# A change to a kernel

A Trainium2 kernel in Tile. Each change is traced through the code before it is run; then its result is given, and at the end why.

## The inputs

The reference program's inputs, by name, type and shape:

~~~text
x: float32 [4, 256, 256]
ctx_512: float32 [4, 64, 64]
g_xattn: float32 [4]
g_ffn: float32 [4]
L0_xattn_Wq: float32 [2048, 256]
L0_xattn_w_kc_q: float32 [16, 128, 192]
L0_xattn_w_kc_kv: float32 [16, 128, 64]
L0_xattn_W_qr: float32 [16, 192, 64]
L0_xattn_W_kr: float32 [16, 64, 64]
L0_xattn_Wo: float32 [256, 2048]
L0_ffn_gate_w: float32 [16, 256]
L0_ffn_gate_b: float32 [16]
L0_ffn_w1: float32 [16, 176, 256]
L0_ffn_b1: float32 [16, 176]
L0_ffn_w2: float32 [16, 256, 176]
L0_ffn_b2: float32 [16, 256]
L0_ffn_w3: float32 [16, 176, 256]
L0_ffn_b3: float32 [16, 176]
L0_ffn_ws1: float32 [352, 256]
L0_ffn_bs1: float32 [352]
L0_ffn_ws2: float32 [256, 352]
L0_ffn_bs2: float32 [256]
L0_ffn_ws3: float32 [352, 256]
L0_ffn_bs3: float32 [352]
L1_xattn_Wq: float32 [2048, 256]
L1_xattn_w_kc_q: float32 [16, 128, 192]
L1_xattn_w_kc_kv: float32 [16, 128, 64]
L1_xattn_W_qr: float32 [16, 192, 64]
L1_xattn_W_kr: float32 [16, 64, 64]
L1_xattn_Wo: float32 [256, 2048]
L1_ffn_w1: float32 [1024, 256]
L1_ffn_b1: float32 [1024]
L1_ffn_w2: float32 [256, 1024]
L1_ffn_b2: float32 [256]
L2_xattn_Wq: float32 [256, 256]
L2_xattn_Wkv_expand: float32 [512, 64]
L2_xattn_Wout: float32 [256, 256]
L2_ffn_weight: float32 [256, 256]
L2_ffn_bias: float32 [256]
L3_xattn_Wq: float32 [256, 256]
L3_xattn_Wkv_expand: float32 [512, 64]
L3_xattn_Wout: float32 [256, 256]
L3_ffn_gate_w: float32 [256, 8]
L3_ffn_w_gate_up: float32 [8, 256, 1024]
L3_ffn_w_down: float32 [8, 512, 256]
L3_ffn_shared_gate_up: float32 [256, 1024]
L3_ffn_shared_down: float32 [512, 256]
~~~

## The kernel

This version passes the check below. Parts that the changes do not touch are left out, as marked.

~~~python
from contextlib import ExitStack
import numpy as np
import concourse.bass as bass
import concourse.tile as tile
from concourse import mybir
from concourse.masks import make_identity
from concourse._compat import with_exitstack
F32 = mybir.dt.float32
BF16 = mybir.dt.bfloat16
F16 = mybir.dt.float16
I32 = mybir.dt.int32
U32 = mybir.dt.uint32
AF = mybir.ActivationFunctionType
ALU = mybir.AluOpType
AX = mybir.AxisListType
P = 128
B, S, D = 4, 256, 256
T = B * S
NT = T // P
TH = 512
NG = T // TH
TPG = TH // P
L, DC = 64, 64
NH, DK, CQ, CQH, R = 16, 128, 192, 96, 64
NP = NH // 2
NQ = NH // 4
EPS = 1e-5
NEG = -1e30
LOWEST = -3e38
TAKEN = 3e38
ROUND = 12582912.0
# ... lines 32 to 36 left out
def _blocks(experts, keep):
    return (T * keep + experts * (P - 1)) // P
NB0, NB3 = _blocks(E0, K0), _blocks(E3, K3)
SURE0, SURE3 = 55, 20
HOT0, HOT3 = 3, 1
W0U = 4 * F0
W0, W3 = W0U + 2 * D, 4 * F3 + 4 * D
BIG = E3 * W3
X0W = E0 * W0
HALF = 16384
EARLY3 = 4
HIDDEN = EARLY3 * W3
C_SLOTS = 3
FIXED = 2 * DC + 8 + 2 * E0 + E0 + 8 + 2 * E3 + 4 + NB0 + 8 + 2 * NT + 1 + L + 2 + 1
FIXED16 = P + NB0 + P + E0 * E0
@with_exitstack
def tile_flamingo(ctx: ExitStack, tc: tile.TileContext, a: dict, out: bass.AP):
    nc = tc.nc
    const = ctx.enter_context(tc.tile_pool(name="const", bufs=1))
    sb = ctx.enter_context(tc.tile_pool(name="sb", bufs=2))
    dram = ctx.enter_context(tc.tile_pool(name="dram", bufs=1, space=bass.MemoryType.DRAM))
    psum = ctx.enter_context(tc.tile_pool(name="psum", bufs=2, space=bass.MemoryType.PSUM))
    def ps_mm():
        return psum.tile([P, 512], F32, tag="mm", name="mm", bufs=4)
    def ps_wide():
        return psum.tile([P, 2, 512], F32, tag="wide", name="wide", bufs=2)
    def t4(shape, name, dtype=F32):
        return sb.tile(shape, dtype, tag="t4", name=name, bufs=6)
    def region(tag, cols, name):
        return sb.tile([P, cols], F32, tag=tag, name=name, bufs=1)
    class Carver:
        def __init__(self, *regions):
            self.left = list(regions)
        def __call__(self, shape, dtype=F32):
            n = int(np.prod(shape[1:]))
            words = n if dtype in (F32, I32) else (n + 1) // 2
# ... lines 73 to 82 left out
    def small(shape, name, bufs=3):
        return sb.tile(shape, F32, tag=name, name=name, bufs=bufs)
    kept: dict = {}
    copies = [0]
    def evacuate(dst, src):
        copies[0] += 1
        if copies[0] % 2:
            nc.scalar.copy(dst, src)
        else:
            nc.vector.tensor_copy(dst, src)
    stream = const.tile([P, NT, D], F32, tag="x", name="x")
    x = [stream[:, t, :] for t in range(NT)]
    big = const.tile([P, BIG], F32, tag="big", name="big")
    def load_x(t, engine):
        engine.dma_start(out=x[t], in_=a["x"][t * P : (t + 1) * P, :])
    for t in range(TPG):
        load_x(t, nc.scalar if t % 2 else nc.sync)
    ident = const.tile([P, P], F32, tag="ident", name="ident")
    make_identity(nc, ident)
    ones = const.tile([P, P], F32, tag="ones", name="ones")
    nc.gpsimd.memset(ones, 1.0)
    eps = const.tile([P, 1], F32, tag="eps", name="eps")
    nc.gpsimd.memset(eps, EPS)
    def output_bias(name, src):
        c = const.tile([P, D], F32, tag="b2", name=name)
        nc.gpsimd.dma_start(out=c[: src.shape[0]], in_=src)
        return c
    fixed = const.tile([P, FIXED], F32, tag="fixed", name="fixed")
    fixed16 = const.tile([P, FIXED16], F16, tag="fixed16", name="fixed16")
    left, left16 = [fixed], [fixed16]
    def take(n, pieces=left):
        cut, pieces[0] = pieces[0][:, :n], pieces[0][:, n:]
        return cut
# ... lines 116 to 122 left out
    block = take(NB0)
# ... lines 124 to 129 left out
    place = take(P, left16)
    block16 = take(NB0, left16)
    before = take(P, left16)
    upto = take(E0 * E0, left16).rearrange("p (e f) -> p e f", e=E0)
    ones16 = const.tile([P, P], F16, tag="ones16", name="ones16")
    causal16 = const.tile([P, L], BF16, tag="causal16", name="causal16")
    ident16 = const.tile([P, P], BF16, tag="ident16", name="ident16")
    bias_0 = const.tile([96, 2 * F0], BF16, tag="bias_0", name="bias_0")
    shared_is = const.tile([96, 2], BF16, tag="shared_is", name="shared_is")
    bd_k = const.tile([P, B, P], F32, tag="bd_k", name="bd_k")
    ctxT = const.tile([DC, B, 2, L], F32, tag="ctxT", name="ctxT")
    tg = const.tile([P, 8], F32, tag="tg", name="tg")
    def whole(src, parts=P):
        def load(w):
            nc.sync.dma_start(out=w[:parts, : src.shape[1]], in_=src)
        return load
    def halves(src, n):
        def load(w):
            nc.sync.dma_start(
                out=w[:, : n * src.shape[1]].rearrange("p (c f) -> p c f", c=n),
                in_=src.rearrange("(c p) f -> p c f", p=P),
            )
        return load
    def head_attention(layer, quant):
        def load(w):
            nc.sync.dma_start(out=w[:, :1024], in_=a[f"L{layer}_q_out"])
            nc.sync.dma_start(out=w[:DC, 1024:1536], in_=a[f"L{layer}_kv"])
            if quant:
                nc.sync.dma_start(
                    out=w[:, 1536:2048].rearrange("p (c d) -> p c d", c=2),
                    in_=a["L2_weight"].rearrange("(c p) d -> p c d", p=P),
                )
        return load
# ... lines 163 to 172 left out
    at = [0, 0]
    def issue(upto=C_SLOTS):
        while at[0] < len(loads) and at[0] - at[1] < upto:
            name, load = loads[at[0]]
            w = sb.tile([P, 2048], F32, tag="C", name=f"w_{name}", bufs=C_SLOTS)
            load(w)
            loaded[name] = w
            at[0] += 1
    def used(name):
        del loaded[name]
        at[1] += 1
        issue()
    def load_experts0(lo, hi):
        w = big[:, lo * W0 : hi * W0].rearrange("p (e n) -> p e n", n=W0)
        for name, parts, at, n in (("w13", P, 0, W0U), ("w2", FC0, W0U, 2 * D)):
            nc.sync.dma_start(
                out=w[:parts, :, at : at + n],
                in_=a[f"L0_{name}"][:, lo * n : hi * n].rearrange("p (e n) -> p e n", n=n),
            )
    def load_experts3(lo, hi, after=None):
        for e in range(lo, hi):
            w = big[:, e * W3 : (e + 1) * W3]
            for name, at, n in (("w_gate_up", 0, 2), ("w_down", 4 * F3, 4)):
# ... lines 196 to 200 left out
                if after is not None:
                    tc.add_manual_dep(
# ... lines 203 to 223 left out
    context = sb.tile([P, 512], F32, tag="low", name="context", bufs=1)
    ctx2, kvr = (context[:, i * B * DC : (i + 1) * B * DC].rearrange("p (b d) -> p b d", b=B) for i in range(2))
    nc.sync.dma_start(out=ctx2.rearrange("p b d -> p (b d)"), in_=a["ctx"])
    b2_0 = const.tile([P, D], F32, tag="b2", name="b2_0")[:X0]
    nc.sync.dma_start(out=b2_0, in_=a["L0_b2"])
    def prepare():
        work = t4([P, 1024], "work")
# ... lines 231 to 236 left out
        for lo, hi in ((0, hd), (hd, 0)):
# ... lines 238 to 245 left out
        ps = ps_mm()
# ... lines 247 to 250 left out
        ps = ps_mm()
# ... lines 252 to 255 left out
        bias_t = sb.tile([P, 512], F32, tag="low", name="bias_t", bufs=1)[:96, : 2 * F0]
# ... lines 257 to 276 left out
    sums0 = [dram.tile([T + P, D], F32, tag=f"sums0{i}", name=f"sums0{i}") for i in range(2)]
    sums3 = [dram.tile([T + P, D], F32, tag="sums3", name="sums3")]
    def zeroed(rows, zeros):
        nc.sync.dma_start(out=rows.rearrange("(p r) d -> p (r d)", p=P), in_=zeros[:, : rows.shape[0] * D // P])
    def tiled(rows, layer):
        order = "(p t) d -> p t d" if layer == 0 else "(t p) d -> p t d"
        return rows[:T].rearrange(order, t=NT)
    def keep_rows(sums, layer):
        for t in range(NT):
            nc.sync.dma_start(out=tiled(sums, layer)[:, t, :], in_=x[t])
    def layernorm(g):
# ... lines 288 to 295 left out
        xn = []
        for i in range(TPG):
            n = sb.tile([P, D], F32, tag="xn", name="xn", bufs=6)
# ... lines 299 to 303 left out
    def transposed(tiles, dtype=F32):
        xT = sb.tile([P, 2, TH], dtype, tag="xT", name="xT", bufs=2)
        for c in range(2):
            ps = ps_mm()
            for i, n in enumerate(tiles):
                nc.tensor.transpose(ps[:, i * P : (i + 1) * P], n[:, c * P : (c + 1) * P], ident)
            evacuate(xT[:, c, :], ps)
        return xT
    def normalised():
        out = []
        for g in range(NG):
            xn = layernorm(g)
            out.append((transposed(xn), xn))
        return out
    def mm2(ps, w, xT):
        for c in range(2):
            nc.tensor.matmul(ps, w(c), xT[:, c, :], start=(c == 0), stop=(c == 1))
    def exponentials(e, src):
        groups, n = e.shape[1], e.shape[2]
        mx = sb.tile([P, 16], F32, tag="mx", name="mx", bufs=3)[:, :groups]
        nc.vector.tensor_reduce(mx, src, AX.X, ALU.max)
        nc.vector.tensor_tensor(e, src, mx.unsqueeze(2).to_broadcast([P, groups, n]), ALU.subtract)
        nc.scalar.activation(e, e, AF.Exp)
    def weights(e):
        groups, n = e.shape[1], e.shape[2]
        sm = sb.tile([P, 16], F32, tag="sm", name="sm", bufs=3)[:, :groups]
        nc.vector.tensor_reduce(sm, e, AX.X, ALU.add)
        nc.vector.reciprocal(sm, sm)
        nc.gpsimd.tensor_tensor(e, e, sm.unsqueeze(2).to_broadcast([P, groups, n]), ALU.mult)
    def softmax_inplace(e, src):
        exponentials(e, src)
        weights(e)
    def transposed_pairs(e):
        aT = t4([P, NP, P], "attnT")
        ev = e.rearrange("p h l -> p (h l)")
        for half in range(2):
            ps = ps_mm()
            for i in range(4):
                pr = half * 4 + i
                nc.tensor.transpose(ps[:, i * P : (i + 1) * P], ev[:, pr * P : (pr + 1) * P], ident)
            nc.scalar.copy(aT[:, half * 4 : half * 4 + 4, :].rearrange("p i t -> p (i t)"), ps)
        return aT
    def gated_add(t, ps, gate):
        nc.vector.scalar_tensor_tensor(x[t], ps, gate, x[t], ALU.mult, ALU.add)
    def in_flight(scores, attend, gate):
        made, outs = {}, {}
        for i in range(NT + 3):
            if i < NT:
                made[i] = scores(i)
            if i >= 3:
                gated_add(i - 3, outs.pop(i - 3)[:, :D], gate)
            if 1 <= i <= NT:
                weights(made[i - 1])
            if 2 <= i < NT + 2:
                outs[i - 2] = attend(i - 2, made.pop(i - 2))
    def in_turn(n, first, second):
        pending = None
        for i in range(n):
            made = first(i)
            if pending is not None:
                second(i - 1, pending)
            pending = made
        second(n - 1, pending)
    def fold_scores0():
        wqk = region("wqk", 2048, "wqk0")
        wide = wqk[:, :1024].rearrange("p (f i s d) -> p f i s d", f=NQ, i=2, s=2)
        rest = wqk[:, 1024:1536].rearrange("p (f s d) -> p f s d", f=NQ, s=2)
# ... lines 371 to 441 left out
    def fold_output(w_kv, parts):
        wvo = sb.tile([P, NP, D], F32, tag="wvo", name="wvo", bufs=1)
# ... lines 444 to 465 left out
    def at_once(steps):
        while True:
            try:
                next(steps)
            except StopIteration as end:
                return end.value
    def streamed(name, cols, n):
        return [
            lambda i=i: (loaded[f"{name}{i}"][:, :cols], n, lambda: used(f"{name}{i}")) for i in range(2)
        ]
    def latents():
        t = big[:, HALF:].rearrange("p (g r t) -> p g r t", g=NG, r=NP)
        return [t[:, g] for g in range(NG)]
    def latent_attend(qcT, wvo, gate, swapped=False):
        vos: dict = {}
        def values(b):
            v = region(("wqk", "weff")[b % 2], 2048, "vo").rearrange("p (q j o) -> p q j o", q=4, j=2)
            for r in range(2):
                pss = [ps_mm() for _ in range(2)]
                for a_ in range(2):
                    for j, ps in enumerate(pss):
                        rows = slice(j * DC, (j + 1) * DC)
                        nc.tensor.matmul(
                            ps[a_ * L : (a_ + 1) * L, :],
                            bd_k[rows, b, j * L : (j + 1) * L],
                            wvo[rows, 4 * r + a_ : 4 * r + a_ + 3 : 2, :],
                            start=True,
                            stop=True,
                        )
                for j, ps in enumerate(pss):
                    evacuate(v[:, 2 * r : 2 * r + 2, (1 - j) if swapped and b >= B // 2 else j, :], ps.rearrange("p (q o) -> p q o", q=2))
            vos[b] = v.rearrange("p q j o -> p (q j) o")
# ... lines 498 to 514 left out
        def attend(t, e):
            aT, vo = transposed_pairs(e), vos[t // 2]
            ps = ps_mm()
            for s in range(NP):
                nc.tensor.matmul(ps[:, :D], aT[:, s, :], vo[:, s, :], start=(s == 0), stop=(s == NP - 1))
            return ps
        in_flight(scores, attend, gate)
    def attention0(gate):
# ... lines 523 to 525 left out
        ring = region("weff", 2048, "rotated").rearrange("p (i s t) -> p i s t", i=2, s=2)
# ... lines 527 to 587 left out
        def finished(f, g):
            for up, ps in enumerate(sums.pop((f, g))):
                last.append(nc.scalar.copy(qcT[g][:, 2 * f + up, :], ps))
# ... lines 591 to 615 left out
        tc.add_manual_dep(
# ... lines 617 to 655 left out
        for j, ps in enumerate(pss):
# ... lines 657 to 692 left out
        for _ in ternary:
# ... lines 694 to 721 left out
    def attention23(layer, gate, kbd, vbd):
# ... lines 723 to 732 left out
        for pss in products:
            q = sb.tile([P, 2, TH], F32, tag="xT", name="qT", bufs=2)
# ... lines 735 to 737 left out
        def scores(t):
# ... lines 739 to 750 left out
            for half in range(2):
                for a in range(2):
                    rows = slice(a * L, (a + 1) * L)
                    nc.tensor.matmul(
                        ps[:, a, half * D : (half + 1) * D],
                        qT[g][rows, half, i * P : (i + 1) * P],
                        kbd[rows, half, t // 2].rearrange("p i l -> p (i l)"),
                        start=not masked,
                        stop=(half == 1 or not masked),
                    )
            e = t4([P, NH, L], "attn")
            src = ps.rearrange("p a (h l) -> p (a h) l", l=L)
            mx = small([P, NH], "mx")
            nc.vector.tensor_reduce(mx, src, AX.X, ALU.max)
            for a in range(2):
                nc.vector.tensor_tensor(
# ... lines 767 to 769 left out
                    .rearrange("p (f i) -> p f i", f=2)
                    .unsqueeze(3)
                    .to_broadcast([P, 2, 4, L]),
                    ALU.subtract,
                )
            nc.scalar.activation(e, e, AF.Exp)
            return e
        def attend(t, e):
# ... lines 778 to 789 left out
            cT = sb.tile([P, 2 * P], F32, tag="xn", name="ctxTok", bufs=6)
# ... lines 791 to 800 left out
    def keyed(layer, gate):
        if layer == 2:
            values = region("wqk", 2048, "values")
            kept[2] = keys_values(2, region("weff", 2048, "kbd2"), values[:, :1024])
            kept["values"] = values[:, 1024:]
        attention23(layer, gate, *kept.pop(layer))
        if layer == 2:
            kept[3] = keys_values(3, region("wvo", 2048, "kbd3"), kept.pop("values"))
    def chosen(xT, w, n, keep, bias, gate, extra, cut):
        lg = ps_mm()
        for t in range(NT):
            g, i = divmod(t, TPG)
            for c in range(2):
                nc.tensor.matmul(
# ... lines 815 to 822 left out
        if bias is None:
            nc.vector.tensor_copy(ranked[:, :, :n], probs)
        else:
            nc.vector.tensor_tensor(
                ranked[:, :, :n], probs, bias.unsqueeze(1).to_broadcast([P, NT, n]), ALU.add
            )
        top = cut([P, NT, 8])
# ... lines 830 to 840 left out
        cw = sb.tile([P, NT, X0], F32, tag="cw", name="cw", bufs=1)[:, :, : n + extra]
        if extra:
            nc.gpsimd.memset(cw[:, :, n:], 1.0)
        nc.vector.tensor_tensor(cw[:, :, :n], mask, probs, ALU.mult)
        if bias is None:
            total = small([P, NT], "total", 1)
            nc.vector.tensor_reduce(total, top[:, :, :keep], AX.X, ALU.add)
            nc.vector.reciprocal(total, total)
            nc.vector.tensor_tensor(
                cw[:, :, :n], cw[:, :, :n], total.unsqueeze(2).to_broadcast([P, NT, n]), ALU.mult
            )
        gated = cut([P, NT, n])
        nc.vector.tensor_scalar(gated, cw[:, :, :n], gate, None, ALU.mult)
        yield
        return cw, gated, mask
    def placed(mask, n, keep, nb, stride, number, cut, keeping):
        order = [cut([P, NT, 8 + n]) for _ in range(2)]
        for o in order:
# ... lines 859 to 863 left out
        ps = ps_mm()
        pos_ps = ps[:, : (NT + 1) * n].rearrange("p (t e) -> p t e", e=n)
        nc.tensor.matmul(pos_ps, before, m16, start=True, stop=False)
        for j in range(1, NT + 1):
            nc.tensor.matmul(pos_ps[:, j:, :], ones16, m16[:, : NT + 1 - j, :], start=False, stop=(j == NT))
        step, at = 1, 0
        while step < n:
            a_, b_ = order[at], order[1 - at]
            nc.vector.tensor_tensor(b_[:, :, 8:], a_[:, :, 8:], a_[:, :, 8 - step : 8 - step + n], ALU.add)
            step, at = 2 * step, 1 - at
        rank = cut([P, NT, n])
        nc.vector.tensor_tensor(rank, order[at][:, :, 8:], mask, ALU.mult)
        yield
        pos = cut([P, NT + 1, n])
# ... lines 878 to 881 left out
        ends = cut([P, n])
        first = cut([P, n])
        nc.vector.tensor_tensor(
            per[:, :, :8],
            pos[:, NT, :].unsqueeze(2).to_broadcast([P, n, 8]),
            full.unsqueeze(1).to_broadcast([P, n, 8]),
            ALU.is_gt,
        )
        nc.vector.tensor_reduce(nblocks, per[:, :, :8], AX.X, ALU.add)
        nc.vector.tensor_tensor(
            per, nblocks.unsqueeze(1).to_broadcast([P, n, n]), upto[:, :n, :n], ALU.mult
        )
        nc.vector.tensor_reduce(ends, per, AX.X, ALU.add)
        nc.vector.tensor_tensor(first, ends, nblocks, ALU.subtract)
        place_of = cut([P, NT, n])
        nc.vector.scalar_tensor_tensor(
            place_of, first.unsqueeze(1).to_broadcast([P, NT, n]), float(P), pos[:, :NT, :], ALU.mult, ALU.add
        )
        yield
        dest = cut([P, keep * NT])
        rank2, place2 = (v.rearrange("p t e -> p (t e)") for v in (rank, place_of))
        for k in range(keep):
            nc.vector.scalar_tensor_tensor(own[:, k, :], rank2, float(k + 1), place2, ALU.is_equal, ALU.mult)
        nc.vector.tensor_reduce(dest, own.rearrange("p k (t e) -> p (k t) e", e=n), AX.X, ALU.add)
        blk = cut([P, keep * NT])
        off = cut([P, keep * NT])
        nc.vector.tensor_scalar(blk, dest, (1.0 - P) / 2, 1.0 / P, ALU.add, ALU.mult)
        nc.vector.tensor_scalar(blk, blk, ROUND, None, ALU.add)
        nc.vector.tensor_scalar(blk, blk, ROUND, None, ALU.subtract)
        nc.vector.scalar_tensor_tensor(off, blk, -float(P), dest, ALU.mult, ALU.add)
        yield
        hit = [cut([P, NT, P], F16) for _ in range(2)]
        val = [cut([P, NT, nb], F16) for _ in range(2)]
        ps = ps_mm()
        src = ps[:, :nb]
        for k in range(keep):
            h, v = hit[k % 2], val[k % 2]
            for t in range(NT):
                m = k * NT + t
                nc.vector.tensor_scalar(h[:, t, :], place, off[:, m : m + 1], None, ALU.is_equal)
                nc.vector.tensor_scalar(
                    v[:, t, :], block16[:, :nb], blk[:, m : m + 1], number[:, t : t + 1], ALU.is_equal, ALU.mult
                )
            for t in range(NT):
# ... lines 926 to 932 left out
            yield
        none = cut([P, nb])
        scatter = keeping([P, nb], I32)
        gather = keeping([P, nb], I32)
        nc.vector.tensor_scalar(none, src, 0.0, spare, ALU.is_equal, ALU.mult)
        nc.vector.scalar_tensor_tensor(scatter, src, -1.0, none, ALU.add, ALU.add)
        nc.vector.tensor_scalar(gather, scatter, T - 1, None, ALU.bitwise_and)
        passed = own.rearrange("p k m -> p (k m)").bitcast(F16)[:, : nb * n].rearrange("p (b e) -> p b e", e=n)
        expert = keeping([P, nb])
        offset = keeping([1, nb], I32)
        used_blocks = keeping([1, 1], I32)
        nc.vector.tensor_copy(used_blocks, ends[0:1, n - 1 : n])
        nc.vector.tensor_tensor(
            passed,
            block[:, :nb].unsqueeze(2).to_broadcast([P, nb, n]),
            ends.unsqueeze(1).to_broadcast([P, nb, n]),
            ALU.is_ge,
        )
        nc.vector.tensor_reduce(expert, passed, AX.X, ALU.add)
        nc.vector.tensor_scalar(expert, expert, n - 1.0, None, ALU.min)
        nc.vector.tensor_scalar(offset, expert[0:1], float(stride), None, ALU.mult)
        return gather, scatter, expert, offset, used_blocks
    def stored(normal, layer, n):
        xd = dram.tile([T, D + n], F32, tag=f"xd{layer}", name=f"xd{layer}")
        for g, xn in enumerate(normal):
            for i, n in enumerate(xn):
                t = g * TPG + i
                nc.sync.dma_start(out=tiled(xd, layer)[:, t, :D], in_=n)
        return xd
    def with_weights(xd, layer, gated):
        nc.sync.dma_start(out=tiled(xd, layer)[:, :, D:], in_=gated)
    class Experts:
        def __init__(self, route, xd, n, nb, stride, width, chunk, sums, w, bias, hTs, between, rows, hot, room):
            self.gather, self.scatter, self.expert, self.offset, self.used = route
            self.xd, self.experts, self.nb, self.stride = xd, n, nb, stride
            self.width, self.chunk, self.n = width, chunk, width // chunk
            self.sums, self.w, self.bias, self.hTs = sums, w, bias, hTs
            self.between = between
            self.rows, self.hot, self.room = rows, hot, room
            self.hits: dict = {}
            self.ring = [sb.tile([P, 4, D], F32, tag="xT", name="ring", bufs=2) for _ in range(2)]
            self.weight: dict = {}
            self.xs: dict = {}
            self.at: dict = {}
            self.st: dict = {}
        def fetch(self, b):
            xs = sb.tile([P, D + self.experts], F32, tag="xn", name="xs", bufs=6)
            nc.gpsimd.indirect_dma_start(
                out=xs,
                out_offset=None,
                in_=self.xd,
                in_offset=bass.IndirectOffsetOnAxis(ap=self.gather[:, b : b + 1].bitcast(U32), axis=0),
            )
            self.xs[b] = xs
        def turn(self, b):
            st = t4([P, 1024], "blk")
            ps = ps_mm()
            for c in range(2):
                nc.tensor.transpose(ps[:, c * P : (c + 1) * P], self.xs[b][:, c * P : (c + 1) * P], ident)
            nc.vector.tensor_copy(st[:, :D], ps[:, :D])
            n = self.experts
            own = small([P, E0], "own")
            w = self.weight[b] = small([P, 1], "weight", 4)
            nc.vector.scalar_tensor_tensor(
                own[:, :n],
                block[:, :n],
                self.expert[:, b : b + 1],
                self.xs.pop(b)[:, D:],
                ALU.is_equal,
                ALU.mult,
                accum_out=w,
            )
            self.st[b] = st
            self.at[b] = nc.tensor.value_load(
                self.offset[0:1, b : b + 1], min_val=0, max_val=self.stride * (self.w.shape[1] // self.stride - 1)
            )
        def up(self, b):
            st, r, n = self.st[b], self.at[b], self.width
            ps = ps_wide()
            s = st[:, D : D + n]
            if self.bias is not None:
                nc.tensor.matmul(
                    ps[:, 0, : 2 * n], self.bias[1][:, b : b + 1].to_broadcast([96, P]), self.bias[0], start=True, stop=False
                )
                for c in range(2):
# ... lines 1018 to 1024 left out
                gate, lin = ps[:, 0, :n], ps[:, 0, n : 2 * n]
            else:
                for c in range(2):
                    for k in range(2):
                        nc.tensor.matmul(
                            ps[:, k, :n],
                            st[:, c * P : (c + 1) * P],
                            self.w[:, bass.ds(r + (2 * c + k) * n, n)],
                            start=(c == 0),
                            stop=(c == 1),
                        )
                gate, lin = ps[:, 0, :n], ps[:, 1, :n]
            nc.scalar.activation(s, gate, AF.Silu)
            nc.vector.scalar_tensor_tensor(s, lin, self.weight.pop(b), s, ALU.mult, ALU.mult)
        def turn_hidden(self, b):
            st, f = self.st[b], self.chunk
            ps = ps_mm()
            for j in range(self.n):
                nc.tensor.transpose(ps[:f, j * P : (j + 1) * P], st[:, D + j * f : D + (j + 1) * f], ident)
            hT = self.hTs(st, b)
            nc.scalar.copy(hT, ps[:f, : self.n * P])
            self.st[b] = st, hT
        def down(self, b):
            (st, hT), r = self.st.pop(b), self.at.pop(b) + 4 * self.width
            ps = ps_mm()
            for j in range(self.n):
                nc.tensor.matmul(
                    ps[:, :D],
                    hT[:, j * P : (j + 1) * P],
                    self.w[: self.chunk, bass.ds(r + j * D, D)],
                    start=(j == 0),
                    stop=(j == self.n - 1),
                )
            y = t4([P, 1024], "extra")[:, :D] if b >= self.sure else self.ring[b // 4 % 2][:, b % 4, :]
            if b % 2:
                nc.vector.tensor_copy(y, ps[:, :D])
            else:
                nc.scalar.copy(y, ps[:, :D])
            if b >= self.sure - self.hot:
                self.hits[b] = self.hit(b), y
                if b >= self.sure:
                    self.add([self.hits.pop(b)])
                return
            nc.gpsimd.indirect_dma_start(
                out=self.sums[b % len(self.sums)],
                out_offset=bass.IndirectOffsetOnAxis(ap=self.scatter[:, b : b + 1].bitcast(U32), axis=0),
                in_=y,
                in_offset=None,
                compute_op=ALU.add,
            )
        def hit(self, b):
            base, step = self.rows
            row, at = small([P, 1], "row"), small([P, NT], "at")
            nc.vector.tensor_copy(row, self.scatter[:, b : b + 1])
            nc.vector.tensor_scalar(at, base, row, -1.0 / step, ALU.subtract, ALU.mult)
            h = self.room(b)
            nc.vector.tensor_tensor(
                h,
                place.unsqueeze(1).to_broadcast([P, NT, P]),
                at.unsqueeze(2).to_broadcast([P, NT, P]),
                ALU.is_equal,
            )
            return h
        def add(self, hits, done=lambda t: None):
            for t in range(0, NT, 2):
                ps = ps_mm()
                for u in range(2):
                    for i, (h, y) in enumerate(hits):
                        nc.tensor.matmul(
                            ps[:, u * D : (u + 1) * D], h[:, t + u, :], y, start=(i == 0), stop=(i == len(hits) - 1)
                        )
                two = stream[:, t : t + 2, :]
                nc.vector.tensor_tensor(two, ps.rearrange("p (u d) -> p u d", u=2), two, ALU.add)
                done(t)
        def run(self, sure, collect, done=lambda t: None):
            self.sure = sure
            self.blocks(0, sure, self.between)
            collect()
            used = nc.values_load(self.used, min_val=0, max_val=self.nb)
            with tc.If(used > sure):
                self.blocks(sure, self.nb, lambda i: None)
            self.add(list(self.hits.values()), done)
        def blocks(self, first, last, between):
            for b in range(first, min(first + 4, last)):
                self.fetch(b)
            for i in range(first, last + 2):
                if i + 4 < last:
                    self.fetch(i + 4)
                if i < last:
                    self.turn(i)
                if i >= first + 2:
                    self.turn_hidden(i - 2)
                if first < i <= last:
                    self.up(i - 1)
                if i >= first + 2:
                    self.down(i - 2)
                between(i)
    def in_three(n, first, second, third):
        for i in range(n + 2):
            for k, f in enumerate((first, second, third)):
                if 0 <= i - k < n:
                    f(i - k)
    def ffn0(gate):
        normal = normalised()
        xT = [xt for xt, _ in normal]
        xd = stored([xn for _, xn in normal], 0, E0)
        work, places = big[:, X0W : BIG - 400], Carver(big[:, BIG - 400 :])
        cut = Carver(work)
        route: list = []
        def routing():
            cw, gated, mask = yield from chosen(xT, gate0, E0, K0, gate0_b, gate, 2, cut)
            route.append(cw)
            with_weights(xd, 0, gated)
            route.append((yield from placed(mask, E0, K0, NB0, W0, number0, cut, places)))
        steps = routing()
        next(steps)
        s13 = loaded["L0_s13"][:, : 2 * W0U].rearrange("p (j c n) -> p j c n", j=2, c=2)
        s2 = loaded["L0_s2"][:FC0, :1024].rearrange("p (j f o) -> p j f o", j=2, f=2)
        held: dict = {}
        def up(t):
            g, i = divmod(t, TPG)
            ps = ps_wide()
            for j in range(2):
                nc.tensor.matmul(
                    ps[:, j, : 2 * F0], shared_is[:, j : j + 1].to_broadcast([96, P]), bias_0, start=True, stop=False
                )
            for c in range(2):
                for j in range(2):
                    nc.tensor.matmul(
                        ps[:, j, : 2 * F0], xT[g][:, c, i * P : (i + 1) * P], s13[:, j, c, :], start=False, stop=(c == 1)
                    )
            st = t4([P, 1024], "shared")
            s = st[:, : 2 * F0].rearrange("p (j f) -> p j f", j=2)
            nc.scalar.activation(s, ps[:, :, :F0], AF.Silu)
            nc.vector.tensor_tensor(s, ps[:, :, F0 : 2 * F0], s, ALU.mult)
            held[t] = st
            next(steps, None)
        def turn(t):
            ps = ps_mm()
            for j in range(4):
                nc.tensor.transpose(ps[:FC0, j * P : (j + 1) * P], held[t][:, j * FC0 : (j + 1) * FC0], ident)
            nc.scalar.copy(held[t][:FC0, 512:], ps[:FC0])
            next(steps, None)
        def down(t):
            hT = held.pop(t)[:FC0, 512:]
            ps = ps_mm()
            for j in range(4):
# ... lines 1172 to 1174 left out
            pt = ps_mm()
            nc.tensor.transpose(pt[:X0, :P], route[0][:, t, :], ident)
            cwT = sb.tile([P, D], F32, tag="xn", name="cwT", bufs=6)[:X0, :P]
            nc.scalar.copy(cwT, pt[:X0, :P])
            nc.tensor.matmul(ps[:, :D], cwT, b2_0, start=False, stop=True)
            gated_add(t, ps[:, :D], gate)
        in_three(NT, up, turn, down)
        for _ in steps:
            pass
        keep_rows(sums0[0], 0)
        placing = route[1]
        expert = placing[2]
        choice = places([96, NB0], BF16)
        nc.vector.tensor_scalar(choice, expert[:96], expert_of, None, ALU.is_equal)
        def hTs(st, b):
            return st[:FC0, 432:688]
        fold = fold1()
        ended = []
        def between(i):
            if i == 3:
                used("L0_s13")
                used("L0_s2")
            if i > 4 and i % 4 == 1 and not ended:
                try:
                    next(fold)
                except StopIteration as end:
                    ended.append(end.value)
        added = []
        def collect():
            more = [t4([P, TPG, D], "more") for _ in range(NG)]
            groups = [slice(g * TPG, (g + 1) * TPG) for g in range(NG)]
            for g in range(NG):
                nc.sync.dma_start(out=stream[:, groups[g], :], in_=tiled(sums0[0], 0)[:, groups[g], :])
            for g in range(NG):
                nc.sync.dma_start(out=more[g], in_=tiled(sums0[1], 0)[:, groups[g], :])
            for t in range(0, NT, 2):
                two, its = slice(t, t + 2), slice(t % TPG, t % TPG + 2)
                added.append(
                    nc.vector.tensor_tensor(stream[:, two, :], stream[:, two, :], more[t // TPG][:, its, :], ALU.add)
                )
        def room(b):
            if b >= SURE0:
                return t4([P, NT, P], "hit")
            return work[:, (b - SURE0 + HOT0) * 1024 :][:, :1024].rearrange("p (t q) -> p t q", t=NT)
        rows = block[:, :NT], float(NT)
        moe = Experts(
            placing, xd, E0, NB0, W0, F0, FC0, sums0, big[:, : E0 * W0], (bias_0, choice), hTs, between, rows, HOT0, room
        )
        moe.run(SURE0, collect)
        kept["fold1"] = ended[0]
        load_experts3(0, EARLY3, added[-1])
    def ffn3(gate):
        normal = normalised()
        xT = [xt for xt, _ in normal]
        xd = stored([xn for _, xn in normal], 3, E3)
        cut = Carver(*(region(tag, 2048, "scratch3") for tag in ("weff", "wqk")))
        route: list = []
        def routing():
            _, gated, mask = yield from chosen(xT, gate3, E3, K3, None, gate, 0, cut)
            with_weights(xd, 3, gated)
            route.append((yield from placed(mask, E3, K3, NB3, W3, number3, cut, cut)))
        steps = routing()
        next(steps)
        gu = loaded["L3_sgu"].rearrange("p (c k n) -> p c k n", c=2, k=2)
        dn = loaded["L3_sd"][:, :1024].rearrange("p (f o) -> p f o", f=4)
        held: dict = {}
        def up(t):
            g, i = divmod(t, TPG)
            ps = ps_wide()
            for c in range(2):
                for k in range(2):
                    nc.tensor.matmul(
                        ps[:, k, :], xT[g][:, c, i * P : (i + 1) * P], gu[:, c, k, :], start=(c == 0), stop=(c == 1)
                    )
            st = t4([P, 1024], "shared")
            s = st[:, :F3]
            nc.scalar.activation(s, ps[:, 0, :], AF.Silu)
            nc.vector.tensor_tensor(s, ps[:, 1, :], s, ALU.mult)
            held[t] = st
            next(steps, None)
        def turn(t):
            ps = ps_mm()
            for j in range(4):
                nc.tensor.transpose(ps[:, j * P : (j + 1) * P], held[t][:, j * P : (j + 1) * P], ident)
            nc.scalar.copy(held[t][:, 512:], ps)
            next(steps, None)
        def down(t):
            hT = held.pop(t)[:, 512:]
            ps = ps_mm()
            for j in range(4):
                nc.tensor.matmul(ps[:, :D], hT[:, j * P : (j + 1) * P], dn[:, j, :], start=(j == 0), stop=(j == 3))
            gated_add(t, ps[:, :D], gate)
        in_three(NT, up, turn, down)
        for _ in steps:
            pass
        used("L3_sgu")
        used("L3_sd")
        keep_rows(sums3[0], 3)
        hidden = region("wvo", 2048, "hidden3")
        def hTs(st, b):
            return hidden[:, (b % 4) * 512 : (b % 4 + 1) * 512]
        def collect():
            for t in range(NT):
                engine = nc.scalar if t % 2 else nc.sync
                engine.dma_start(out=x[t], in_=tiled(sums3[0], 3)[:, t, :])
        def done(t):
            engine = nc.scalar if t % 4 else nc.sync
            rows = slice(t * P, (t + 2) * P)
            engine.dma_start(out=out[rows].rearrange("(t p) d -> p t d", p=P), in_=stream[:, t : t + 2, :])
        hits = sb.tile([P, 2048], F32, tag="C", name="hits", bufs=C_SLOTS)
        def room(b):
            if b >= SURE3:
                return t4([P, NT, P], "hit")
            return hits[:, (b - SURE3 + HOT3) * 1024 :][:, :1024].rearrange("p (t q) -> p t q", t=NT)
        moe = Experts(
            route[0],
            xd,
            E3,
            NB3,
            W3,
            F3,
            P,
            sums3,
            big,
            None,
            hTs,
            lambda i: None,
            (full, 1.0),
            HOT3,
            room,
        )
        moe.run(SURE3, collect, done)
    def ternary(k):
        return loaded[f"L1_w{k}"][:, :1024].bitcast(BF16)
    def three_terms(terms, v, rest):
        nc.scalar.copy(terms[0], v)
        nc.gpsimd.tensor_tensor(rest, v, terms[0], ALU.subtract)
        nc.vector.tensor_copy(terms[1], rest)
        nc.vector.tensor_tensor(terms[2], rest, terms[1], ALU.subtract)
    def ternary1():
        n = D * 1024
        sums = small([P, 2], "sums", 1)
        for k in range(2):
            part = small([P, 16], "part", 2)
            for i in range(4):
                nc.vector.tensor_reduce(
                    part[:, i * 4 : (i + 1) * 4],
                    loaded[f"L1_w{k + 1}"][:, i * 512 : (i + 1) * 512].rearrange("p (a b) -> p a b", a=4),
                    AX.X,
                    ALU.add,
                    apply_absolute_value=True,
                )
                yield
            nc.vector.tensor_reduce(sums[:, k : k + 1], part, AX.X, ALU.add)
        ps = ps_mm()
        nc.tensor.matmul(ps[:, :2], ones, sums, start=True, stop=True)
        thr = small([P, 2], "thr", 1)
        nthr = small([P, 2], "nthr", 1)
        nc.vector.tensor_scalar(thr, ps[:, :2], 1.0 / n, 0.7, ALU.mult, ALU.mult)
        nc.vector.tensor_scalar(nthr, thr, -1.0, None, ALU.mult)
        for k in range(2):
            for i in range(4):
                v = loaded[f"L1_w{k + 1}"][:, i * 512 : (i + 1) * 512]
                low = sb.tile([P, 512], F32, tag="low", name="low", bufs=1)
                nc.vector.tensor_scalar(low, v, nthr[:, k : k + 1], None, ALU.is_le)
                nc.vector.scalar_tensor_tensor(
                    ternary(k + 1)[:, i * 512 : (i + 1) * 512], v, thr[:, k : k + 1], low, ALU.is_ge, ALU.subtract
                )
                yield
    def ffn1(gate):
# ... lines 1345 to 1348 left out
        def inputs(g):
            two = sb.tile([P, 2, 2, TH], BF16, tag="xT", name="xT", bufs=2)
            more = t4([P, 1024], "more")
            third = more[:, :512].bitcast(BF16).rearrange("p (c t) -> p c t", c=2)
            xn = layernorm(g)
            for c in range(2):
                ps = ps_mm()
                for i, n in enumerate(xn):
                    nc.tensor.transpose(ps[:, i * P : (i + 1) * P], n[:, c * P : (c + 1) * P], ident)
                rest = more[:, 512:]
                nc.scalar.copy(two[:, 0, c, :], ps)
                nc.vector.tensor_tensor(rest, ps, two[:, 0, c, :], ALU.subtract)
                nc.scalar.copy(two[:, 1, c, :], rest)
                nc.vector.tensor_tensor(third[:, c, :], rest, two[:, 1, c, :], ALU.subtract)
            return two[:, 0], two[:, 1], third
        xT = [inputs(0)]
        def up(g):
            for f2 in range(4):
                if g == 0 and f2 == 2:
                    xT.append(inputs(1))
                h = t4([P, 2, TH], "h")
                for j in range(2):
                    f = 2 * f2 + j
                    ps = ps_mm()
                    for k, term in enumerate(xT[g]):
                        for c in range(2):
                            nc.tensor.matmul(
# ... lines 1376 to 1384 left out
        def down(g, terms):
            for i in range(TPG):
# ... lines 1387 to 1396 left out
                y = sb.tile([P, D], F32, tag="xn", name="y", bufs=6)
                nc.vector.tensor_tensor(y, ps[:, :D], b2_1, ALU.add)
                gated_add(g * TPG + i, y, gate)
        in_turn(NG, up, down)
        used("L1_w1")
        used("L1_w2")
        load_experts3(EARLY3, E3)
    def quantised(q, v, inv):
        nc.vector.tensor_scalar(q, v, inv, ROUND, ALU.mult, ALU.add)
        nc.vector.tensor_scalar(q, q, ROUND, 127.0, ALU.subtract, ALU.min)
        nc.vector.tensor_scalar(q, q, -128.0, None, ALU.max)
    def ffn2(gate):
        bias_2 = output_bias("bias_2", a["L2_bias"].partition_broadcast(P))
        w = loaded["L2"][:, 1536:2048].rearrange("p (c d) -> p c d", c=2)
        ws = small([P, 2], "ws", 1)
        inv = small([P, 2], "wsi", 1)
        nc.vector.tensor_reduce(ws, w, AX.X, ALU.max, apply_absolute_value=True)
        nc.vector.tensor_scalar(ws, ws, 1e-8, 1.0 / 127.0, ALU.max, ALU.mult)
        nc.vector.reciprocal(inv, ws)
        wq = t4([P, 2, D], "wq")
        diag = t4([P, 2, P], "diag")
        for c in range(2):
            quantised(wq[:, c, :], w[:, c, :], inv[:, c : c + 1])
            nc.vector.tensor_scalar(diag[:, c, :], ident, ws[:, c : c + 1], None, ALU.mult)
        used("L2")
        wqT = t4([P, 2, D], "wqT", BF16)
        ps = ps_mm()
        for d in range(2):
# ... lines 1425 to 1428 left out
        evacuate(wqT.rearrange("p d o -> p (d o)"), ps)
        wsb = t4([P, D], "wsb")
        ps = ps_mm()
        nc.tensor.matmul(ps[:, :D], ones, diag.rearrange("p c o -> p (c o)"), start=True, stop=True)
        evacuate(wsb, ps[:, :D])
        for g in range(NG):
            xn = layernorm(g)
            xs = small([P, TPG], "xs")
            xi = small([P, TPG], "xi")
            for i, n in enumerate(xn):
                nc.vector.tensor_reduce(xs[:, i : i + 1], n, AX.X, ALU.max, apply_absolute_value=True)
            nc.vector.tensor_scalar(xs, xs, 1.0 / 127.0, 1e-12, ALU.mult, ALU.max)
            nc.vector.reciprocal(xi, xs)
            for i, n in enumerate(xn):
                quantised(n, n, xi[:, i : i + 1])
            xqT = transposed(xn, BF16)
            for i in range(TPG):
                ps = ps_mm()
# ... lines 1447 to 1450 left out
                y = sb.tile([P, D], F32, tag="xn", name="y", bufs=6)
                nc.vector.scalar_tensor_tensor(y, ps[:, :D], xs[:, i : i + 1], wsb, ALU.mult, ALU.mult)
                nc.vector.tensor_tensor(y, y, bias_2, ALU.add)
                gated_add(g * TPG + i, y, gate)
    steps = [
        attention0,
        ffn0,
        attention1,
        ffn1,
        lambda gate: keyed(2, gate),
        ffn2,
        lambda gate: keyed(3, gate),
        ffn3,
    ]
    for i, step in enumerate(steps):
        k = 4 * (i % 2) + i // 2
        step(tg[:, k : k + 1])
def _rope(length, dim):
    f32 = np.float32
    inv = f32(1.0) / np.power(f32(10000.0), np.arange(0, dim, 2, dtype=f32) / f32(dim))
    f = np.arange(length, dtype=f32)[:, None] * inv[None, :].astype(f32)
    return np.repeat(np.sin(f), 2, axis=-1), np.repeat(np.cos(f), 2, axis=-1)
def _halves(w):
    return w.reshape(2, P, -1).transpose(1, 0, 2).reshape(P, -1)
def _layout(i):
    a = {
        "x": i["x"].reshape(T, D),
        "ctx": np.tile(i["ctx_512"].transpose(1, 0, 2).reshape(L, -1), (2, 1)),
# ... lines 1479 to 1482 left out
    a["ropeq"] = np.stack([np.tile(ropeq[:64], (2, 1, 1, 1)), np.tile(ropeq[64:], (4, 1, 1, 1))], axis=1)
# ... lines 1484 to 1486 left out
    ropek = np.tile(np.stack([cos, sin], axis=1), (2, 1, 1))
    for n in (0, 1):
# ... lines 1489 to 1500 left out
        if n == 0:
# ... lines 1502 to 1504 left out
            a["L0_qk"] = np.concatenate([wq, kc], axis=2)
        else:
            a["L1_qr"] = w["W_qr"].reshape(NH, 2, CQH, R).transpose(2, 1, 0, 3).reshape(CQH, -1)
            kr = w["W_kr"].reshape(NP, 2, DC, R).transpose(1, 3, 0, 2).reshape(2 * R, -1)
# ... lines 1509 to 1523 left out
    a["L0_b13"] = np.tile(np.pad(np.concatenate([b1, b3], axis=1), ((0, 32 - X0), (0, 0))), (3, 1))
# ... lines 1525 to 1539 left out
def _fixed(i, ropek):
    row = np.arange(P)[:, None]
# ... lines 1542 to 1564 left out
    def beside(parts, dtype):
        parts = [p.reshape(P, -1) if p.ndim > 1 else np.tile(p, (P, 1)) for p in parts]
        return np.concatenate(parts, axis=1).astype(dtype)
    return beside(wide, np.float32), beside(narrow, np.float16)
def kernel(**inputs):
# ... lines 1570 to 1574 left out
    aps = {
        k[3:]: nc.dram_tensor(k, v.shape, mybir.dt.from_np(v.dtype), kind="ExternalInput").ap()
        for k, v in arrays.items()
    }
    out = nc.dram_tensor("out_dram", (T, D), F32, kind="ExternalOutput").ap()
# ... lines 1580 to 1584 left out
~~~

## The check

Each version is built for the chip and then run in the instruction-level simulator with its race detector on. The run must end, and the outputs must be finite and agree with the reference within bounds. A version can fail by a data race, a semaphore race, a deadlock, NaN or inf, wrong values, a read of memory that it has not written, or a refusal by the build. The simulator fills memory that was never written with NaN and refuses most reads of bytes that still belong to an earlier tile. Tile gives a tile its slot at its first write; tiles of one tag take their slots in the order in which the code first writes them, while other ready work may be reordered; a deadlock over slots is found when the kernel is built. The race detector takes semaphore waits and drains, with what follows from them, as order. Queue order serves between TensorE's matmuls and transposes, except in the row-tile case below; on another engine it does not order a compute instruction's write after an earlier compute instruction's read, whatever the distance. It also counts as data races, when nothing orders them, two engines on one PSUM bank and 32-partition quadrant, reads included; two matmuls from different row tiles of one tiling mode into one bank and quadrant; and two Pool instructions in which different Q7 cores both read or both write the same 16 partitions, the cores being counted from each operand's start partition. A wait on an engine's compute instruction covers its earlier compute instructions. Most reads of SBUF or PSUM bytes last written under another tensor's name are refused, padding included.

## Change 1, to the kernel above

~~~diff
--- before.py
+++ after.py
@@ -969,7 +969,7 @@
             self.sums, self.w, self.bias, self.hTs = sums, w, bias, hTs
             self.between = between
             self.rows, self.hot, self.room = rows, hot, room
-            self.hits: dict = {}
+            self.held: list = []
             self.ring = [sb.tile([P, 4, D], F32, tag="xT", name="ring", bufs=2) for _ in range(2)]
             self.weight: dict = {}
             self.xs: dict = {}
@@ -1055,15 +1055,22 @@
                     start=(j == 0),
                     stop=(j == self.n - 1),
                 )
-            y = t4([P, 1024], "extra")[:, :D] if b >= self.sure else self.ring[b // 4 % 2][:, b % 4, :]
+            r = min(b, self.sure) % 8
+            y = self.ring[r // 4][:, r % 4, :]
             if b % 2:
                 nc.vector.tensor_copy(y, ps[:, :D])
             else:
                 nc.scalar.copy(y, ps[:, :D])
             if b >= self.sure - self.hot:
-                self.hits[b] = self.hit(b), y
-                if b >= self.sure:
-                    self.add([self.hits.pop(b)])
+                row = small([P, 1], "row", 4)
+                nc.vector.tensor_copy(row, self.scatter[:, b : b + 1])
+                if b < self.sure:
+                    self.held.append(([self.hit(row, h, i) for h, i in self.room(b)], y))
+                else:
+                    for t in range(0, NT, TPG):
+                        low = sb.tile([P, 512], F32, tag="low", name="low", bufs=1)
+                        hit = self.hit(row, low.rearrange("p (t q) -> p t q", t=TPG), t)
+                        self.add([([hit], y)], t, t + TPG)
                 return
             nc.gpsimd.indirect_dma_start(
                 out=self.sums[b % len(self.sums)],
@@ -1072,44 +1079,43 @@
                 in_offset=None,
                 compute_op=ALU.add,
             )
-        def hit(self, b):
+        def hit(self, row, h, first):
             base, step = self.rows
-            row, at = small([P, 1], "row"), small([P, NT], "at")
-            nc.vector.tensor_copy(row, self.scatter[:, b : b + 1])
-            nc.vector.tensor_scalar(at, base, row, -1.0 / step, ALU.subtract, ALU.mult)
-            h = self.room(b)
+            n = h.shape[1]
+            at = small([P, NT], "at")
+            nc.vector.tensor_scalar(at[:, :n], base[:, first : first + n], row, -1.0 / step, ALU.subtract, ALU.mult)
             nc.vector.tensor_tensor(
                 h,
-                place.unsqueeze(1).to_broadcast([P, NT, P]),
-                at.unsqueeze(2).to_broadcast([P, NT, P]),
+                place.unsqueeze(1).to_broadcast([P, n, P]),
+                at[:, :n].unsqueeze(2).to_broadcast([P, n, P]),
                 ALU.is_equal,
             )
-            return h
-        def add(self, hits, done=lambda t: None):
-            for t in range(0, NT, 2):
+            return h, first
+        def add(self, held, lo=0, hi=NT, done=lambda t: None):
+            for t in range(lo, hi, 2):
                 ps = ps_mm()
-                for u in range(2):
-                    for i, (h, y) in enumerate(hits):
-                        nc.tensor.matmul(
-                            ps[:, u * D : (u + 1) * D], h[:, t + u, :], y, start=(i == 0), stop=(i == len(hits) - 1)
-                        )
+                for u in (t, t + 1):
+                    for i, (hits, y) in enumerate(held):
+                        h = next(h[:, u - v, :] for h, v in hits if v <= u < v + h.shape[1])
+                        at = (u - t) * D
+                        nc.tensor.matmul(ps[:, at : at + D], h, y, start=(i == 0), stop=(i == len(held) - 1))
                 two = stream[:, t : t + 2, :]
                 nc.vector.tensor_tensor(two, ps.rearrange("p (u d) -> p u d", u=2), two, ALU.add)
                 done(t)
         def run(self, sure, collect, done=lambda t: None):
             self.sure = sure
-            self.blocks(0, sure, self.between)
+            self.blocks(0, sure, self.between, 4)
             collect()
             used = nc.values_load(self.used, min_val=0, max_val=self.nb)
             with tc.If(used > sure):
-                self.blocks(sure, self.nb, lambda i: None)
-            self.add(list(self.hits.values()), done)
-        def blocks(self, first, last, between):
-            for b in range(first, min(first + 4, last)):
+                self.blocks(sure, self.nb, lambda i: None, 1)
+            self.add(self.held, done=done)
+        def blocks(self, first, last, between, ahead):
+            for b in range(first, min(first + ahead, last)):
                 self.fetch(b)
             for i in range(first, last + 2):
-                if i + 4 < last:
-                    self.fetch(i + 4)
+                if i + ahead < last:
+                    self.fetch(i + ahead)
                 if i < last:
                     self.turn(i)
                 if i >= first + 2:
@@ -1199,7 +1205,7 @@
                     next(fold)
                 except StopIteration as end:
                     ended.append(end.value)
-        added = []
+        added, hits = [], []
         def collect():
             more = [t4([P, TPG, D], "more") for _ in range(NG)]
             groups = [slice(g * TPG, (g + 1) * TPG) for g in range(NG)]
@@ -1213,9 +1219,13 @@
                     nc.vector.tensor_tensor(stream[:, two, :], stream[:, two, :], more[t // TPG][:, its, :], ALU.add)
                 )
         def room(b):
-            if b >= SURE0:
-                return t4([P, NT, P], "hit")
-            return work[:, (b - SURE0 + HOT0) * 1024 :][:, :1024].rearrange("p (t q) -> p t q", t=NT)
+            i = b - SURE0 + HOT0
+            if i < 2:
+                if not hits:
+                    hits.append(region("wqk", 2048, "hits"))
+                return [(hits[0][:, i * 1024 : (i + 1) * 1024].rearrange("p (t q) -> p t q", t=NT), 0)]
+            cuts = [sb.tile([P, D], F32, tag="xn", name="hits", bufs=6) for _ in range(0, NT, 2)]
+            return [(c.rearrange("p (t q) -> p t q", t=2), 2 * i) for i, c in enumerate(cuts)]
         rows = block[:, :NT], float(NT)
         moe = Experts(
             placing, xd, E0, NB0, W0, F0, FC0, sums0, big[:, : E0 * W0], (bias_0, choice), hTs, between, rows, HOT0, room
@@ -1283,9 +1293,8 @@
             engine.dma_start(out=out[rows].rearrange("(t p) d -> p t d", p=P), in_=stream[:, t : t + 2, :])
         hits = sb.tile([P, 2048], F32, tag="C", name="hits", bufs=C_SLOTS)
         def room(b):
-            if b >= SURE3:
-                return t4([P, NT, P], "hit")
-            return hits[:, (b - SURE3 + HOT3) * 1024 :][:, :1024].rearrange("p (t q) -> p t q", t=NT)
+            at = (b - SURE3 + HOT3) * 1024
+            return [(hits[:, at : at + 1024].rearrange("p (t q) -> p t q", t=NT), 0)]
         moe = Experts(
             route[0],
             xd,
~~~

### Trace

1. The hunks in order.
- `self.hits` dict becomes the list `self.held`.
- `down`: `y` always comes from `self.ring`, slot `min(b, self.sure) % 8`; new `row` (tag "row", bufs 4); extra blocks use tag "low" (bufs 1) in two halves.
- `hit`: takes `row`, `h`, `first`; slices `base` and `at`.
- `add`: range `lo..hi`, picks a piece per token tile `u`; PSUM tag "mm".
- `run`/`blocks`: fetch depth `ahead`, 4 outside the `If` and 1 inside; tag "xn" (bufs 6).
- `ffn0.room`: hits move from `work` (inside `big`) to a "wqk" region (bufs 1) and four "xn" tiles.
- `ffn3.room`: the same "C" tile, returned as a list.

2. Does `r` clash in `down`? The earlier `r = self.at.pop(b) + 4 * self.width` is consumed by the matmul loop before `r = min(b, self.sure) % 8` rebinds it. In `ffn0.room` the comprehension's `i` is local to the comprehension. Neither name is misread.

3. Ring slots. For b < sure, `r // 4` equals `b // 4 % 2` and `r % 4` equals `b % 4`, so the slot is unchanged.
- Layer 0, sure 55, hot 3: held blocks 52, 53, 54 use r = 4, 5, 6. Extra blocks use 55 % 8 = 7, last used by block 47, whose scatter has read it.
- Layer 3, sure 20, hot 1: held block 19 uses r = 3. Extras use 20 % 8 = 4.

No held `y` is overwritten. Each extra block's `add` is traced inside its own `down`, so the next write to slot 7 is a write after read on one tile, which Tile orders with semaphores.

4. `hit` arithmetic. `at = (base[first+j] - row) * (-1/step)`, and `h[p, j, q] = (place[q] == at[p, j])`.
- Layer 0: `base = block[:, :NT]`, step 8.
- Layer 3: `base = full`, step 1. Its layout is in `_fixed`, left out. The old code wrote `at` of width NT from it, so its width is 8 and `[first:first+4]` stays inside.
- Only `at[:, :n]` is written and only that part is read.
- `low` is 512 = 4 × 128 words, fully written by the `is_equal` on VectorE. Each "xn" cut is 256 = 2 × 128 words, also fully written.

All operands are SBUF operands on VectorE starting at partition 0.

5. `add` indexing. For block 54 the pieces start at 0, 2, 4, 6 with width 2, so u = 5 selects the piece at 4, row 1. For extras, t = 0 covers u 0..3 and t = 4 covers u 4..7. In one bank the group for u = t runs from start to stop before the group for u = t+1 starts. The Trainium skill, "PSUM — Partial Sum Buffer", states that a first matmul clears the written-bits over the bank but not the data, and that matmuls complete in program order. The finished first half therefore survives, and all 512 columns are written before the VectorE read.

6. Do the "xn" slots suffice in layer 0? In `blocks(0, 55, …, 4)` the last fetch, block 54, comes at i = 50. `turn(54)` at i = 54 pops the last `xs`. `down(54)` runs at i = 56 and takes four cuts, which stay live until the final `add`. Two slots remain.
- Inside the `If`: `fetch(55)` takes one slot. At i = 55 `fetch(56)` takes the other and `turn(55)` frees the first. At i = 56 `fetch(57)` waits only on `turn(55)`, traced earlier.
- The peak is 4 + 2 = 6, which equals bufs.
- `collect` uses "t4", not "xn".
- `fold1` is left out, so any "xn" tile it keeps cannot be seen.

On the printed lines the count fits exactly.

7. The "wqk" region in layer 0. `room(52)` is called in `down(52)` at i = 54. Its tile is first written by `hit` there and last read by the final `add`. With bufs 1, the previous "wqk" tile must be released by readers that do not depend on anything after this point.
- `between` steps `fold` at i = 5, 9, …, 53 at the latest, which is at most 13 calls before i = 54. A later call would need i = 57, and the loop ends at 56. Since `ended[0]` is read, the fold has finished by i = 53, so none of its instructions follow the new tile's first write.
- The result `kept["fold1"]` lives into `attention1`. If it sat in "wqk", the hits tile would wait on `attention1`, which waits on `add`, and that would be a cycle.
- `fold1` and `attention1` are left out, so the tag is not visible.
- The printed users of "wqk" are `fold_scores0` (layer 0 attention, finished), `values(b)` in `latent_attend` (b even), `keyed(2)` and `ffn3`. The next printed one is `values(0)` in the later attention. It comes after `add` in the code, and `add` reads nothing of it, so it only waits for the slot.
- `values` takes both "wqk" and "weff" while reading `wvo`, and `fold_output` places that under tag "wvo". The output fold is therefore not in "wqk".

The printed lines show no long-lived holder of "wqk" across i = 54.

8. Tag "low" inside the `If`. Other holders are `context` (`ctx2`, `kvr`), `bias_t` and the `low` tiles of `ternary1`. The passing code already writes `bias_t` after `context` in the single slot. The `ternary1` tiles are each read by the next instruction. If `ternary1` is traced in `attention1`, it comes after the `If` and waits only for the block's tiles.
- Inside `down(b)`: the first `low` is written, then read by four matmuls, then released. The second `low` waits on those matmuls.
- The matmuls need "mm" slots. The `ps` of `down` is already evacuated, and each `add` tile is freed by a VectorE add traced before the second `hit`.

The chain runs forward only.

9. Small tags. "row" with bufs 4 has a single allocation site and is read by at most four `hit` calls. "at" with bufs 3 is released by the following `is_equal`. Space grows by one 32-byte slot. The "wqk", "xn", "low" and "C" sizes are unchanged, and "t4" pressure falls because `extra` and `hit` are gone.

10. Removed dependences. `load_experts3(0, EARLY3, added[-1])` writes `big`. Formerly the hits lived in `work`, part of `big`, and they no longer do. Inside the `If`, reads of `self.w` remain reads of the same tile `big`, tracked as before. `gather`, `scatter` and `offset` sit in `big[:, BIG-400:]`, untouched by the diff. New: a ring tile made outside the `If` is now written inside it. Ring slots 4..6 are read after the block and slot 7 only inside it, so a skipped block leaves nothing unwritten for the final `add`.

11. Layer 3. `room(19)` gives `at = 0`, columns 0..1023 of `hits`, written before the final `add`. The scratch in "wqk" is not requested again, and no "xn" cuts are held.

12. Weighing. Indices, shapes, PSUM groups and first writes all close on printed lines. What remains is slot deadlock: "wqk" (step 7) if the unseen fold result lives there, then "xn" with no spare slot (step 6). Neither follows from the printed code. The riskiest new access is the write of the "wqk" hits tile at i = 54. It is closed, as far as printed, by `if i > 4 and i % 4 == 1 and not ended`, which finishes the fold by i = 53. The version is expected to pass, with deadlock as the main alternative.

Verdict before the run: it passes the check (chance of passing: 62 in 100).

### Result

The version deadlocked.

~~~text
DeadlockException: Deadlock detected!
Tile bias_2_6254 (needed by I-6255, InstDMACopy from kernel.py::108) is waiting for a slot of tag 'b2' of pool 'const' (bufs=1); all of that tag's slots are held by b2_1_5254.
Tile w_L3_5736 (needed by I-5737, InstDMACopy from kernel.py::155) is waiting for a slot of tag 'C' of pool 'sb' (bufs=3); all of that tag's slots are held by w_L1_w1_3426, w_L1_w2_3744, w_L2_3898.
Tile xs_4149 (needed by I-4148, BassTileConditionalBlock from kernel.py::1110) is waiting for a slot of tag 'xn' of pool 'sb' (bufs=6); only 4 of that tag's slots are held (by hits_4108, hits_4109, hits_4110, hits_4111), but this control-flow block can't start until as many are free as its body uses.
If the tiles on a line above must be live at the same time, raise bufs= for their tag or give some of them another tag.
  line 1589, in kernel: with tile.TileContext(nc) as tc:
~~~

## Trying a fix

The third line of the message is the fault. `room(54)` takes four "xn" tiles, hits_4108 to hits_4111, which live until the `add` after the `If`. Two of six slots remain, while the conditional block, which first needs xs_4149, cannot start until as many are free as its body uses. Step 6 counted two live `xs` tiles, but the wait shows the body's use exceeds two; `ahead` 1 does not cap it. The "b2" and "C" waits are likely downstream, behind later feed-forward layers. The line with `cuts` set it off. A repair must hold 1024 words across the `If` under a tag the body does not allocate. `moe.ring[0]` has exactly that: blocks 48 to 51 use it last, blocks 52 to 54 and the extras use rows of `ring[1]`.

~~~diff
--- before.py
+++ after.py
@@ -1225,6 +1225,5 @@
                     hits.append(region("wqk", 2048, "hits"))
                 return [(hits[0][:, i * 1024 : (i + 1) * 1024].rearrange("p (t q) -> p t q", t=NT), 0)]
-            cuts = [sb.tile([P, D], F32, tag="xn", name="hits", bufs=6) for _ in range(0, NT, 2)]
-            return [(c.rearrange("p (t q) -> p t q", t=2), 2 * i) for i, c in enumerate(cuts)]
+            return [(moe.ring[0].rearrange("p a (u q) -> p (a u) q", q=P), 0)]
         rows = block[:, :NT], float(NT)
         moe = Experts(
~~~

No "xn" tile is now held across the `If`, so all six slots can become free for its body, and no space is added. The hit for block 54 overwrites ring rows 0 to 3 after the scatters of blocks 48 to 51; Tile orders that write after those reads. No later layer 0 block writes those rows. The remaining risk is a second fault the deadlock hid, such as the single "low" slot inside the block. Chance of passing: 80 in 100.

The patched version passed the check.

The pass confirms that freeing "xn" cures the build's deadlock; the patched version was not run on a chip. The tile for block 54 is now one piece, written only after the scatters of blocks 48 to 51 have read the ring, so the four-piece split is given up. That a repair must use "a tag the body does not allocate" is too strong: the message also offers a larger `bufs=` for the tag, which takes more space.

## Why change 1 failed

The deciding rule comes from the message: a control-flow block cannot start until as many slots of a tag are free as its body uses. The hits are released only by the `add` after the block, so the wait closes on itself. In the passing kernel the same `fetch` was safe because the held hits lay in `work`, outside "xn".

On a chip. The build stops while the instructions are being ordered, so no program exists and nothing reaches a chip.

The trace in hindsight. Step 6 reached the right tag and closed it wrongly: "The peak is 4 + 2 = 6, which equals bufs." It assumed, unchecked, that the `tc.If` can start with only as many slots free as its tiles hold at one time, as in straight-line code, so that `fetch(57)` reusing the slot freed by `turn(55)` would be enough. The exposure was visible in the printed code and belonged first among the risks.

Step 12 ranked "wqk" above "xn". The patched version keeps `region("wqk", 2048, "hits")` and passes, so the cycle suspected in step 7 does not occur there. Step 8 reasoned about "low" in the same straight-line way; the patched version leaves that use in the body and passes, with no "low" tile held across the block by the printed lines.

To carry over. When a change keeps tiles live across a `tc.If`, check every tag that the body also allocates from: the block starts only when the slots its body uses are free, so a peak count in trace order that just equals `bufs` does not show that it fits.
